# A change to a kernel

A Trainium2 kernel in raw Bass. Each change is traced through the code before it is run; then its result is given, and at the end why.

## The inputs

The reference program's inputs, by name, type and shape:

~~~text
x: float32 [16, 128, 256]
ctx_1024: float32 [16, 128, 256]
L0_attn_Q_w: float32 [16, 256, 64]
L0_attn_Q_b: float32 [16, 64]
L0_attn_K_w: float32 [16, 256, 64]
L0_attn_K_b: float32 [16, 64]
L0_attn_V_w: float32 [16, 256, 64]
L0_attn_V_b: float32 [16, 64]
L0_attn_O_w: float32 [16, 64, 256]
L0_attn_O_b: float32 [256]
L0_xattn_Wq: float32 [256, 1024]
L0_xattn_Wkv: float32 [256, 2048]
L0_xattn_Wout: float32 [1024, 256]
L0_xattn_bout: float32 [256]
L0_ffn_gate_w: float32 [8, 256]
L0_ffn_up_w: float32 [8, 256, 256]
L0_ffn_up_b: float32 [8, 256]
L0_ffn_down_w: float32 [8, 256, 256]
L0_ffn_down_b: float32 [8, 256]
L0_ffn_sh_up_w: float32 [256, 256]
L0_ffn_sh_up_b: float32 [256]
L0_ffn_sh_down_w: float32 [256, 256]
L0_ffn_sh_down_b: float32 [256]
~~~

## The kernel

This version passes the check below. Parts that the changes do not touch are left out, as marked.

~~~python
from contextlib import ExitStack
import concourse.bass as bass
from concourse import mybir
F32 = mybir.dt.float32
F32R = mybir.dt.float32r
U32 = mybir.dt.uint32
ALU = mybir.AluOpType
ACT = mybir.ActivationFunctionType
AX = mybir.AxisListType
P = 128
SEQS, S, D = 16, 128, 256
HEADS, DH = 16, 64
TOK = SEQS * S
KT = D // P
GROUP = 512
G = TOK // GROUP
GT = GROUP // P
QUADS = HEADS // 4
UNITS = QUADS * G
SLOTS = 2 * UNITS
SPQ = 2 * G
QW = 4 * DH
NX = 9
NE = 8
# ... lines 25 to 27 left out
INNER = HEADS * DH
IT = INNER // P
# ... lines 30 to 42 stand in the diff
            return st.enter_context(nc.sbuf_tensor(name, shape, dt))
        def sem(name):
            return st.enter_context(nc.semaphore(name))
        xt_hi = sb("xt_hi", [P, KT, TOK], F32R)
        xt_lo = sb("xt_lo", [P, KT, TOK], F32R)
        xacc = sb("xacc", [P, TOK // P, D])
        w_raw = sb("w_raw", [P, 4, KT, QW])
        w_hi = sb("w_hi", [P, 4, KT, QW], F32R)
        w_lo = sb("w_lo", [P, 4, KT, QW], F32R)
        qkv = sb("qkv", [P, 12 * GROUP])
        probs = sb("probs", [P, 2, 2, GROUP])
        probs_t = sb("probs_t", [P, 2, GROUP])
        ot_hi = sb("ot_hi", [P, 2, GROUP], F32R)
        ot_lo = sb("ot_lo", [P, 2, GROUP], F32R)
# ... lines 57 to 59 left out
        down_lo = sb("down_lo", [P, NX, KT * D], F32R)
        ex_raw = sb("ex_raw", [P, 2, KT * D])
# ... lines 62 to 74 stand in the diff
        eps = sb("eps", [P, 1])
        iota8 = sb("iota8", [P, GT, NE])
# ... lines 77 to 98 left out
        comb_f = sb("comb_f", [P, GT, NX])
        comb_t = sb("comb_t", [NX, GROUP])
# ... lines 101 to 115 stand in the diff
        hid_lo = [ot_lo[:, :, :], w_lo[:, 0:2, :, :].rearrange("p a k n -> p a (k n)")]
        bank = [st.enter_context(nc.psum_tensor(f"bank{i}", [P, GROUP], F32)) for i in range(8)]
        sc_bank = bank[0:2]
        tr_bank = bank[2:4]
        pv_bank = bank[4]
        pj_bank = bank[5:7]
# ... lines 122 to 137 stand in the diff
        qk_ready, v_ready, o_added = sem("qk_ready"), sem("v_ready"), sem("o_added")
        scores, masked, exped = sem("scores"), sem("masked"), sem("exped")
        rsum_ready, probs_ready = sem("rsum_ready"), sem("probs_ready")
        transposed, pt_a, pt_b = sem("transposed"), sem("pt_a"), sem("pt_b")
# ... lines 142 to 149 stand in the diff
        comb_tp, comb_t_ready = sem("comb_tp"), sem("comb_t_ready")
        bias_done, bias_used = sem("bias_done"), sem("bias_used")
        up_done, silu_done, hid_hi_done, hid_ready = sem("up_done"), sem("silu_done"), sem("hid_hi_done"), sem("hid_ready")
        down_done, down_used, y_ready = sem("down_done"), sem("down_used"), sem("y_ready")
        block = st.enter_context(nc.Block())
        def wait_apart(eng, semaphore, value, *more):
# ... lines 156 to 163 stand in the diff
            return pe.matmul(o, a_lo, b_hi, start=False, stop=last)
        class Slot:
            def __init__(s, t, pl):
# ... lines 167 to 177 left out
                s.evac_o = full or 2 <= p <= SLOTS + 1
                s.proj = full or p // 2 + 1 < UNITS
# ... lines 180 to 206 stand in the diff
                    src = w_quads[bass.ds(t, 1), :, part, :, :].rearrange("o p a k n -> (o p) a k n")
                    sp.dma_start(w_raw[:, part, :, :], src).then_inc(in_raw[i], 16)
                for e3 in range(EPQ):
                    e = t * EPQ + (e3 - EPQ)
                    for i in range(2):
                        src = w_experts[i, bass.ds(e, 1), :, :].rearrange("e p n -> (e p) n")
# ... lines 213 to 228 stand in the diff
            sp.wait_ge(out_done, 16 * G)
        @block.gpsimd
        def _(pool):
# ... lines 232 to 234 left out
            nc.gpsimd.affine_select(out=ident[:, :], in_=ident[:, :], compare_op=ALU.not_equal, fill=1.0, base=0,
                                    pattern=[[-1, P]], channel_multiplier=1).then_inc(consts_ready, 1)
            nc.gpsimd.affine_select(out=mask[:, :], in_=mask[:, :], compare_op=ALU.is_ge, fill=NEG, base=0,
# ... lines 238 to 260 stand in the diff
                    nc.gpsimd.tensor_tensor(hid_lo[e % 2], hid[e % 2], hid_hi[e % 2].bitcast(F32),
# ... lines 262 to 299 stand in the diff
                               xt_hi[:, k, slices(g, GROUP)], xt_lo[:, k, slices(g, GROUP)], k == 0, k == KT - 1)
                mm.then_inc(proj_qk, 1)
# ... lines 302 to 308 left out
            def project_o(half, o):
                for j in range(2):
                    tok = slices(half * 2 + j, P)
                    for k in range(KT):
# ... lines 313 to 335 stand in the diff
                            if s.static is None or s.static >= 4:
# ... lines 337 to 342 stand in the diff
                    if s.pp == 1 and f < 2 and s.proj:
                        pe.wait_ge(qk_ready, s.u(4, 4 + 3 + f))
                        if f == 0 and s.gn == 0:
                            pe.wait_ge(w_split[1], s.qn + 1)
                        project_v(f, s.gn, o)
# ... lines 348 to 353 stand in the diff
                            pe.wait_ge(ot_ready, s.u(2, 0))
# ... lines 355 to 357 left out
                def score(h):
                    if h == 0:
# ... lines 360 to 367 stand in the diff
                                       kt[s.ub][rows_h, s.pp, slices(j, P)], start=True, stop=True)
                    mm.then_inc(scores, 1)
                def turn(h):
                    pe.wait_ge(probs_ready, s.n(2, h - 1))
                    if s.static is None or s.static >= 2:
                        pe.wait_ge((pt_a, pt_b)[h], s.n(1, -1))
                    for j in range(GT):
                        mm = pe.transpose(tr_bank[h][:, slices(j, P)], probs[:, 1 - s.par, h, slices(j, P)], ident[:, :])
# ... lines 376 to 389 stand in the diff
                    pe.wait_ge(pt_b, s.n(1, 0))
                    pe.wait_ge(v_ready, s.u(2, 2 if s.pp == 1 else 0))
# ... lines 392 to 394 left out
                    for j in range(GT):
                        for h in range(2):
                            c = (1 - s.pp) * P + h * DH
                            mm = pe.matmul(pv_bank[slices(h, DH), slices(j, P)], vb[:, j, c:c + DH],
# ... lines 399 to 426 stand in the diff
                mm.then_inc(x2_tp, 1)
            def route(g):
                pe.wait_ge(x2_t_ready, g * 2 + 2)
                for j in range(GT):
                    for k in range(KT):
                        mm = pe.matmul(fr_bank[0][:, slices(j, NE)], x2_t[:, k, slices(j, P)], gate[:, k, :],
                                       start=(k == 0), stop=(k == KT - 1))
                mm.then_inc(logit_done, 1)
            def comb_turn(g):
                pe.wait_ge(comb_ready, g + 1)
                for j in range(GT):
                    mm = pe.matmul(fr_bank[1][0:NX, slices(j, P)], comb[:, j, :], ident[:, :], start=True, stop=True)
                mm.then_inc(comb_tp, 1)
            def bias(g):
                pe.wait_ge(comb_t_ready, g + 1)
                for j in range(GT):
                    mm = pe.matmul(fr_bank[j // 2][:, slices(j % 2, D)], comb_t[:, slices(j, P)], down_b[:, :],
                                   start=True, stop=True)
                    if j % 2 == 1:
                        mm.then_inc(bias_done, 1)
# ... lines 447 to 466 left out
            def down(g, e):
                pe.wait_ge(hid_ready, g * NX + (e + 1))
                for half in range(2):
# ... lines 470 to 474 left out
                    for j in (2 * half, 2 * half + 1):
                        for k in range(KT):
                            mm = three(pe, dn_bank[half][:, slices(j % 2, D)], hid_hi[e % 2][:, k, slices(j, P)],
                                       hid_lo[e % 2][:, k, slices(j, P)], down_hi[:, e, slices(k, D)],
# ... lines 479 to 523 stand in the diff
            act.wait_ge(in_cols, 16)
            for f in range(4):
                act.wait_ge(proj_qk, f + 1)
                take_qk(f, 0, 0, 0)
# ... lines 528 to 533 stand in the diff
                        wait_apart(act, proj_qk, s.u(4, 4 + f + 1))
# ... lines 535 to 538 left out
                def exps(h):
                    for j in range(GT):
                        act.wait_ge(masked, s.n(8, 4 * h + j + 1))
                        tile = probs[:, s.par, h, slices(j, P)]
# ... lines 543 to 574 stand in the diff
                    nc.scalar.activation(x2_t[:, k, :], fr_bank[k][:, :], ACT.Copy).then_inc(x2_t_ready, 1)
            def route_exp(g):
                act.wait_ge(shift_ready, g + 1)
                nc.scalar.activation(expd[:, :, :], shifted[:, :, :], ACT.Exp).then_inc(exp_ready, 1)
            def take_comb(g):
                act.wait_ge(comb_tp, g + 1)
                nc.scalar.activation(comb_t[:, :], fr_bank[1][0:NX, :], ACT.Copy).then_inc(comb_t_ready, 1)
            def hidden(g, e):
# ... lines 583 to 592 left out
                act.wait_ge(silu_done, g * (2 * NX) + (2 * e + 2))
                nc.scalar.activation(hid_hi[e % 2], hid[e % 2], ACT.Copy).then_inc(hid_hi_done, 1)
# ... lines 595 to 642 stand in the diff
                    for j in range(GT):
# ... lines 644 to 646 left out
                def normalise(h):
# ... lines 648 to 651 left out
                    nc.vector.tensor_tensor(tile, tile, rsum[:, h, :].unsqueeze(2).to_broadcast([P, GT, P]), ALU.mult
# ... lines 653 to 665 stand in the diff
                    dve.wait_ge(transposed, s.n(2, -1))
                    nc.vector.tensor_copy(probs_t[:, 0, :], tr_bank[0][:, :]).then_inc(pt_a, 1)
# ... lines 668 to 672 left out
                if s.front:
# ... lines 674 to 683 stand in the diff
                    wait(dve, dve_step, s.g * s.per_body + s.c)
# ... lines 685 to 698 left out
            def tile_of(g):
                def src(j):
# ... lines 701 to 706 stand in the diff
                ch.step(apply(tile_of(g), x1, mv, std, rstd))
                ch.step(nc.vector.tensor_tensor(x1, x1, bcast[:, D:2 * D].unsqueeze(1).to_broadcast([P, GT, D]),
                                                ALU.add))
            def add_cross(g):
# ... lines 711 to 719 stand in the diff
                apply(lambda j: x1[:, j, :], x2, mv, std, rstd).then_inc(x2_ready, 1)
            def split_x2(g):
                dve.wait_ge(x2_t_ready, g * 2 + 2)
                cols_g = bass.ds(g * GROUP, GROUP)
                ch.step(nc.vector.tensor_copy(xt_hi[:, :, cols_g], x2_t))
                nc.vector.tensor_tensor(xt_lo[:, :, cols_g], x2_t, xt_hi[:, :, cols_g].bitcast(F32), ALU.subtract
                                        ).then_inc(x2_split, 1)
# ... lines 727 to 774 left out
            def add_expert(g, e):
                for half in range(2):
                    dve.wait_ge(down_done, g * (2 * NX) + (2 * e + half + 1))
                    if e > 0:
                        dve.wait_ge(down_used, g * (2 * NX) + (2 * e - 1 + half))
                    for j in (2 * half, 2 * half + 1):
                        last = nc.vector.scalar_tensor_tensor(
                            out=yacc[:, j, :], in0=dn_bank[half][:, slices(j % 2, D)], scalar=comb_f[:, j, e:e + 1],
                            in1=yacc[:, j, :], op0=ALU.mult, op1=ALU.add)
                    last.then_inc(down_used, 1)
            def finish(g):
# ... lines 786 to 789 left out
                    dve.wait_ge(out_done, g * 16)
# ... lines 791 to 813 stand in the diff
                ffn_and_front(g, True)
            ffn_and_front(G - 1, False)
def kernel(**inputs):
# ... lines 817 to 820 left out
    def heads_in(w):
# ... lines 822 to 827 stand in the diff
    def by_partition(w):
# ... lines 829 to 845 stand in the diff
    nc = bacc.Bacc("TRN2", target_bir_lowering=False, num_devices=1)
    aps = {k: nc.dram_tensor(f"in_{k}", v.shape, F32, kind="ExternalInput").ap() for k, v in arrays.items()}
    out = nc.dram_tensor("out_0", (TOK, D), F32, kind="ExternalOutput").ap()
    decoder_program(nc, out=out, **aps)
    r = run_bass_kernel_spmd(nc, [{f"in_{k}": v for k, v in arrays.items()}], core_ids=[0])
    return r.results[0]["out_0"].reshape(SEQS, S, D)
~~~

## The check

Each version is built for the chip and then run in the instruction-level simulator with its race detector on. The run must end, and the outputs must be finite and agree with the reference within bounds. A version can fail by a data race, a semaphore race, a deadlock, NaN or inf, wrong values, a read of memory that it has not written, or a refusal by the build. The simulator fills memory that was never written with NaN and refuses most reads of bytes that still belong to an earlier tile.

## Change 1, to the kernel above

~~~diff
--- before.py
+++ after.py
@@ -30,13 +30,14 @@
 Q, K, V, O = range(4)
 PARTS = (slice(Q, V), slice(V, O), slice(O, O + 1))
 EPQ = NX // (QUADS - 1)
-X2_TURN = 4
-FRONT_STEPS = 27
-BODY_STEPS = 23
+LAG = 2
+CROSS, X2_TURN, ROUTE = 2, 5, 6
+FRONT_STEPS = 25
+BODY_STEPS = 22
 def slices(i, n):
     return slice(i * n, (i + 1) * n)
-def decoder_program(nc, x, ctx_in, w_quads, w_o, w_v, w_out, w_experts, w_gate, col_bias, row_bias,
-                    down_bias, out):
+def decoder_program(nc, x, x_t, ctx_t_in, w_quads, w_cross, w_experts, w_gate, col_bias, row_bias, down_bias,
+                    out):
     st = ExitStack()
     with st:
         def sb(name, shape, dt=F32):
@@ -62,13 +63,10 @@
         wvo = sb("wvo", [P, KT, D])
         gate = sb("gate", [P, KT, NE])
         cols = sb("cols", [P, 2 * IT + IT + 2 * NX])
-        rows = sb("rows", [1, 2 * D])
-        brow = sb("brow", [1, 2 * D])
         bcast = sb("bcast", [P, 2 * D])
         down_b = sb("down_b", [NX, D])
         ident = sb("ident", [P, P])
         mask = sb("mask", [P, P])
-        ones = sb("ones", [1, P])
         negmax = sb("negmax", [P, 2, 2, GT])
         sums = sb("sums", [P, 2, 2, GT])
         rsum = sb("rsum", [P, 2, GT])
@@ -101,15 +99,14 @@
         qt = [qkv[:, (2 * b) * GROUP:(2 * b + 2) * GROUP].rearrange("p (a n) -> p a n", a=2) for b in range(2)]
         kt = [qkv[:, (4 + 2 * b) * GROUP:(6 + 2 * b) * GROUP].rearrange("p (a n) -> p a n", a=2) for b in range(2)]
         vv = [qkv[:, (8 + 2 * b) * GROUP:(10 + 2 * b) * GROUP].rearrange("p (t n) -> p t n", t=GT) for b in range(2)]
-        wv_raw = qkv[:, 0:4 * GROUP].rearrange("p (k n) -> p k n", k=KT)
-        wv_t = qkv[:, 4 * GROUP:8 * GROUP].rearrange("p (i n) -> p i n", i=IT)
-        wout_raw = qkv[:, 8 * GROUP:12 * GROUP].rearrange("p (i n) -> p i n", i=IT)
-        wo_all = probs[:, :, :, :].rearrange("p a b n -> p (a b n)").rearrange("p (i n) -> p i n", i=IT)
-        def tile4(i):
-            return qkv[:, 2 * i * GROUP:2 * (i + 1) * GROUP].rearrange("p (t n) -> p t n", t=GT)
-        ctx_n, x1, x2, yacc = tile4(0), tile4(1), tile4(2), tile4(3)
-        ctx_t = qkv[:, 8 * GROUP:10 * GROUP].rearrange("p (k n) -> p k n", k=KT)
-        x2_t = qkv[:, 10 * GROUP:12 * GROUP].rearrange("p (k n) -> p k n", k=KT)
+        xt_raw = [xacc[:, slices(b, GT), :].rearrange("p t n -> p (t n)").rearrange("p (k n) -> p k n", k=KT)
+                  for b in range(G)]
+        w_flat = w_raw[:, :, :, :].rearrange("p a k n -> p (a k n)")
+        x1 = w_flat[:, 0:2 * GROUP].rearrange("p (t n) -> p t n", t=GT)
+        ctx_t = w_flat[:, 2 * GROUP:4 * GROUP].rearrange("p (k n) -> p k n", k=KT)
+        x2 = qkv[:, 0:2 * GROUP].rearrange("p (t n) -> p t n", t=GT)
+        x2_t = qkv[:, 4 * GROUP:6 * GROUP].rearrange("p (k n) -> p k n", k=KT)
+        yacc = qkv[:, 2 * GROUP:4 * GROUP].rearrange("p (t n) -> p t n", t=GT)
         hid = [probs[:, b, :, :] for b in range(2)]
         yout = probs_t[:, :, :].rearrange("p a n -> p (a n)").rearrange("p (t n) -> p t n", t=GT)
         hid_hi = [ot_hi[:, :, :], w_hi[:, 0:2, :, :].rearrange("p a k n -> p a (k n)")]
@@ -122,16 +119,17 @@
         up_bank = [bank[0:2], bank[2:4]]
         dn_bank = bank[4:6]
         fr_bank = bank[6:8]
+        in_xt = [sem(f"in_xt{b}") for b in range(G)]
         in_x = [sem(f"in_x{b}") for b in range(G)]
-        in_quad = sem("in_quad")
-        in_wo, in_cols, in_cross, in_small = sem("in_wo"), sem("in_cols"), sem("in_cross"), sem("in_small")
+        in_quad = [sem("in_quad_qk"), sem("in_quad_v"), sem("in_quad_o")]
+        in_cols, in_bcast, in_small, in_cross = sem("in_cols"), sem("in_bcast"), sem("in_small"), sem("in_cross")
         in_raw = [sem("in_raw_qk"), sem("in_raw_v"), sem("in_raw_o")]
         in_ex = [sem("in_up"), sem("in_down")]
         in_ctx, out_done = sem("in_ctx"), sem("out_done")
         consts_ready = sem("consts_ready")
         pool_step, pool_half = sem("pool_step"), sem("pool_half")
-        xt_psum, xt_hi_ready, xt_ready = sem("xt_psum"), sem("xt_hi_ready"), sem("xt_ready")
-        setup_pe, setup_act, setup_dve = sem("setup_pe"), sem("setup_act"), sem("setup_dve")
+        xt_hi_ready, xt_ready, x_ready = sem("xt_hi_ready"), sem("xt_ready"), sem("x_ready")
+        wvo_step, wvo_ready = sem("wvo_step"), sem("wvo_ready")
         w_split = [sem("w_split_qk"), sem("w_split_v"), sem("w_split_o")]
         ex_split = [sem("up_split"), sem("down_split")]
         proj_qk, proj_v, proj_o = sem("proj_qk"), sem("proj_v"), sem("proj_o")
@@ -142,8 +140,7 @@
         pv_done, ot_hi_ready, ot_ready = sem("pv_done"), sem("ot_hi_ready"), sem("ot_ready")
         var_ready, std_ready, dve_step = sem("var_ready"), sem("std_ready"), sem("dve_step")
         var3_ready, std3_ready = sem("var3_ready"), sem("std3_ready")
-        ctx_tp, ctx_t_ready, cross_done, cross_used = (sem("ctx_tp"), sem("ctx_t_ready"), sem("cross_done"),
-                                                       sem("cross_used"))
+        cross_done, cross_used = sem("cross_done"), sem("cross_used")
         x2_ready, x2_tp, x2_t_ready, x2_split = sem("x2_ready"), sem("x2_tp"), sem("x2_t_ready"), sem("x2_split")
         logit_done, shift_ready, exp_ready, comb_ready = (sem("logit_done"), sem("shift_ready"),
                                                           sem("exp_ready"), sem("comb_ready"))
@@ -156,8 +153,12 @@
             pairs = [(semaphore, value), *zip(more[::2], more[1::2])]
             pairs = [(s, v if isinstance(v, int) else eng.to_reg(v)) for s, v in pairs]
             eng.wait_ge(consts_ready, 3)
+            if eng is nc.scalar:
+                eng.wait_ge(in_cols, 16)
             for s, v in pairs:
                 eng.wait_ge(s, v)
+        def v_bias(s):
+            return cols[:, bass.ds(s.qo2 * 2 + (2 * IT + s.pp), 1)]
         def three(pe, o, a_hi, a_lo, b_hi, b_lo, first, last):
             pe.matmul(o, a_hi, b_hi, start=first, stop=False)
             pe.matmul(o, a_hi, b_lo, start=False, stop=False)
@@ -180,27 +181,42 @@
                 s.oproj = s.pp == 1 and (full or p >= 3)
                 s.gn = (pl // 2 + 1) % G
                 s.qn = t + (pl // 2 + 1) // G
+                s.qo2 = t + (pl // 2 - 1) // G
                 s.go = (pl // 2 - 1) % G
                 s.qo = t + (pl // 2 - 1) // G
             def n(s, per_slot, c):
                 return s.t * (SPQ * per_slot) + (s.pl * per_slot + c)
             def u(s, per_unit, c):
                 return s.t * (G * per_unit) + (s.pl // 2 * per_unit + c)
-        def all_slots(eng, emit):
+        def all_slots(eng, emit, behind={}):
             for p in range(3):
                 emit(Slot(0, p))
+                behind.get(p, lambda: None)()
             with eng.Fori(0, QUADS - 1) as t:
                 for pl in range(3, 3 + SPQ):
                     emit(Slot(t, pl))
             for pl in range(3, SPQ + 2):
                 emit(Slot(QUADS - 1, pl))
+                behind.get((QUADS - 1) * SPQ + pl, lambda: None)()
         @block.sync
         def _(sp):
+            def load_xt(b):
+                src = x_t[:, slices(b, GROUP)].rearrange("(k p) n -> p k n", p=P)
+                sp.dma_start(xt_raw[b], src).then_inc(in_xt[b], 16)
+            load_xt(0)
+            for i, part in enumerate(PARTS):
+                sp.dma_start(w_raw[:, part, :, :], w_quads[0, :, part, :, :]).then_inc(in_quad[i], 16)
+                if i < 2:
+                    load_xt(i + 1)
+            load_xt(3)
             for b in range(G):
+                if b > 0:
+                    sp.wait_ge(wvo_step, b)
+                sp.dma_start(ex_raw[:, :, :], w_cross[b]).then_inc(in_cross, 16)
+                sp.wait_ge(xt_ready, b + 1)
                 sp.dma_start(xacc[:, slices(b, GT), :], x[slices(b, GROUP), :].rearrange("(t p) d -> p t d", p=P)
                              ).then_inc(in_x[b], 16)
-                if b == 0:
-                    sp.dma_start(w_raw[:, :, :, :], w_quads[0]).then_inc(in_quad, 16)
+            sp.wait_ge(wvo_step, G)
             with sp.Fori(1, QUADS) as t:
                 for i, part in enumerate(PARTS):
                     sp.wait_ge(w_split[i], t)
@@ -213,16 +229,17 @@
                         sp.dma_start(ex_raw[:, i, :], src).then_inc(in_ex[i], 16)
                     wait_apart(sp, ex_split[0], e + 1, ex_split[1], e + 1)
             def load_ctx(g):
-                src = ctx_in[bass.ds(g * GROUP, GROUP), :].rearrange("(t p) d -> p t d", p=P)
-                sp.dma_start(ctx_n, src).then_inc(in_ctx, 16)
+                src = ctx_t_in[:, bass.ds(g * GROUP, GROUP)].rearrange("(k p) n -> p k n", p=P)
+                sp.dma_start(ctx_t, src).then_inc(in_ctx, 16)
             def store(g):
                 sp.wait_ge(y_ready, g + 1)
                 dst = out[bass.ds(g * GROUP, GROUP), :].rearrange("(t p) d -> p t d", p=P)
                 sp.dma_start(dst, yout).then_inc(out_done, 16)
-            sp.wait_ge(scores, 2 * SLOTS)
+            for i in range(3):
+                sp.wait_ge(w_split[i], QUADS)
             load_ctx(0)
             with sp.Fori(0, G - 1) as g:
-                sp.wait_ge(ctx_tp, g + 1)
+                sp.wait_ge(cross_done, g * 2 + 2)
                 load_ctx(g + 1)
                 store(g)
             store(G - 1)
@@ -238,23 +255,33 @@
                                     pattern=[[-1, P]], channel_multiplier=1).then_inc(consts_ready, 1)
             nc.gpsimd.iota(iota8[:, :, :], pattern=[[0, GT], [1, NE]], base=0, channel_multiplier=0,
                            allow_small_or_imprecise_dtypes=True).then_inc(consts_ready, 1)
+            pool.wait_ge(in_bcast, 16)
+            for b in range(G):
+                tile = xacc[:, slices(b, GT), :]
+                pool.wait_ge(in_x[b], 16)
+                nc.gpsimd.tensor_tensor(tile, tile, bcast[:, 0:D].unsqueeze(1).to_broadcast([P, GT, D]), ALU.add
+                                        ).then_inc(x_ready, 1)
             def split(hi, lo, raw, half, done):
                 nc.gpsimd.tensor_copy(hi, raw).then_inc(half, 1)
                 pool.wait_ge(half, done[1])
                 nc.gpsimd.tensor_tensor(lo, raw, hi.bitcast(F32), ALU.subtract).then_inc(done[0], 1)
             steps_per_quad = len(PARTS) + 2 * EPQ
+            def split_part(t, i, step):
+                wait_apart(pool, in_raw[i], t * 16, (proj_qk, proj_v, proj_o)[i], t * (G * (4, 2, 2)[i]))
+                part = PARTS[i]
+                split(w_hi[:, part, :, :], w_lo[:, part, :, :], w_raw[:, part, :, :], pool_half,
+                      (w_split[i], (t - 1) * steps_per_quad + step))
             with pool.Fori(1, QUADS) as t:
-                for i, part in enumerate(PARTS):
-                    wait_apart(pool, in_raw[i], t * 16, (proj_qk, proj_v, proj_o)[i], t * (G * (4, 2, 2)[i]))
-                    split(w_hi[:, part, :, :], w_lo[:, part, :, :], w_raw[:, part, :, :], pool_half,
-                          (w_split[i], t * steps_per_quad + (i + 1 - steps_per_quad)))
+                split_part(t, 0, 1)
+                split_part(t, 1, 2)
                 for e3 in range(EPQ):
                     for i, (hi, lo) in enumerate(((up_hi, up_lo), (down_hi, down_lo))):
                         e = t * EPQ + (e3 - EPQ)
                         wait_apart(pool, in_ex[i], e * 16 + 16)
                         split(hi[:, bass.ds(e, 1), :].rearrange("p e n -> p (e n)"),
                               lo[:, bass.ds(e, 1), :].rearrange("p e n -> p (e n)"), ex_raw[:, i, :], pool_half,
-                              (ex_split[i], t * steps_per_quad + (len(PARTS) + 2 * e3 + i + 1 - steps_per_quad)))
+                              (ex_split[i], (t - 1) * steps_per_quad + (2 * e3 + i + 3)))
+                split_part(t, 2, steps_per_quad)
             with pool.Fori(0, G) as g:
                 for e in range(NX):
                     pool.wait_ge(hid_hi_done, g * NX + (e + 1))
@@ -262,38 +289,6 @@
                                             ALU.subtract).then_inc(hid_ready, 1)
         @block.tensor
         def _(pe):
-            pe.wait_ge(consts_ready, 1)
-            for b in range(G):
-                pe.wait_ge(in_x[b], 16)
-                for k in range(KT):
-                    for j in range(GT):
-                        mm = pe.transpose(bank[b * KT + k][:, slices(j, P)], xacc[:, b * GT + j, slices(k, P)],
-                                          ident[:, :])
-                    mm.then_inc(xt_psum, 1)
-            pe.wait_ge(in_cross, 32)
-            for f in range(IT // 2):
-                pe.wait_ge(xt_ready, f + 1)
-                for i in range(2 * f, 2 * f + 2):
-                    for k in range(KT):
-                        mm = pe.transpose(bank[f][:, (i % 2) * D + k * P:(i % 2) * D + (k + 1) * P],
-                                          wv_raw[:, k, slices(i, P)], ident[:, :])
-                mm.then_inc(setup_pe, 1)
-            pe.wait_ge(in_cols, 16)
-            pe.wait_ge(in_wo, 16)
-            pe.wait_ge(xt_ready, 5)
-            for i in range(IT):
-                mm = pe.matmul(bank[4][0:1, 0:D], cols[:, 2 * IT + i:2 * IT + i + 1], wo_all[:, i, :],
-                               start=(i == 0), stop=(i == IT - 1))
-            mm.then_inc(setup_pe, 1)
-            pe.wait_ge(setup_act, IT // 2)
-            pe.wait_ge(xt_ready, 7)
-            for m in range(KT):
-                for i in range(IT):
-                    mm = pe.matmul(bank[6][:, slices(m, D)], wv_t[:, i, slices(m, P)], wout_raw[:, i, :],
-                                   start=(i == 0), stop=(i == IT - 1))
-            mm.then_inc(setup_pe, 1)
-            pe.wait_ge(setup_dve, 2)
-            pe.matmul(bank[5][:, :], ones[0:1, :], brow[0:1, :], start=True, stop=True).then_inc(setup_pe, 1)
             def project_qk(part, pair, g, o):
                 for k in range(KT):
                     mm = three(pe, o, w_hi[:, part, k, slices(pair, P)], w_lo[:, part, k, slices(pair, P)],
@@ -313,23 +308,28 @@
                         mm = three(pe, o[:, slices(j, D)], ot_hi[:, k, tok], ot_lo[:, k, tok],
                                    w_hi[:, O, k, :], w_lo[:, O, k, :], k == 0, k == KT - 1)
                 mm.then_inc(proj_o, 1)
-            pe.wait_ge(xt_ready, G * KT)
+            pe.wait_ge(xt_ready, 1)
             pe.wait_ge(w_split[0], 1)
             for f in range(4):
-                if f == 0:
-                    pe.wait_ge(setup_dve, 3)
-                elif f == 1:
-                    pe.wait_ge(setup_act, IT // 2 + 1)
-                else:
+                if f >= 2:
                     pe.wait_ge(qk_ready, f - 1)
                 project_qk((Q, K)[f // 2], f % 2, 0, pj_bank[f % 2][:, :])
             for f in range(2):
                 pe.wait_ge(qk_ready, 3 + f)
                 pe.wait_ge(w_split[1], 1)
                 project_v(f, 0, pj_bank[f][:, :])
+            pe.wait_ge(consts_ready, 3)
+            def cross_weights(r):
+                pe.wait_ge(in_cross, 16 * (r + 1))
+                for i in range(2):
+                    for m in range(KT):
+                        mm = pe.matmul(bank[7][:, slices(m, D)], ex_raw[:, 0, i * D + m * P:i * D + (m + 1) * P],
+                                       ex_raw[:, 1, slices(i, D)], start=(r == 0 and i == 0 and m == 0),
+                                       stop=(r == G - 1 and i == 1), skip_group_check=True)
+                mm.then_inc(wvo_step, 1)
             def slot(s):
                 def fill(f):
-                    o = pj_bank[f % 2][:, :]
+                    o = pj_bank[0 if s.static == SLOTS + 1 else f % 2][:, :]
                     if s.pp == 0 and s.proj:
                         if f < 2:
                             pe.wait_ge(v_ready, s.u(2, f + 1))
@@ -337,6 +337,8 @@
                                 pe.wait_ge(o_added, s.u(2, f - 3))
                         else:
                             pe.wait_ge(qk_ready, s.u(4, 4 + f - 1))
+                        if f == 0 and s.static is not None and s.gn > 0:
+                            pe.wait_ge(xt_ready, s.gn + 1)
                         if f == 0 and s.gn == 0:
                             pe.wait_ge(w_split[0], s.qn + 1)
                         project_qk((Q, K)[f // 2], f % 2, s.gn, o)
@@ -348,6 +350,8 @@
                     if s.oproj and f >= 2:
                         if s.proj:
                             pe.wait_ge(v_ready, s.u(2, 2 + f - 1))
+                        elif s.static == SLOTS + 1 and f == 3:
+                            pe.wait_ge(o_added, s.u(2, -1))
                         else:
                             pe.wait_ge(o_added, s.u(2, f - 1 - 4))
                         if f == 2:
@@ -360,8 +364,6 @@
                         pe.wait_ge(qk_ready, s.u(4, 4))
                     if s.first > 0 or s.static is None:
                         pe.wait_ge(masked, s.n(8, -4 + 4 * h))
-                    elif h == 0:
-                        pe.wait_ge(setup_act, IT // 2)
                     for j in range(GT):
                         rows_h = slices(h, DH)
                         mm = pe.matmul(sc_bank[h][:, slices(j, P)], qt[s.ub][rows_h, s.pp, slices(j, P)],
@@ -376,14 +378,14 @@
                     mm.then_inc(transposed, 1)
                 if s.front:
                     score(0)
+                if s.back:
+                    turn(0)
                 fill(0)
                 if s.back:
-                    turn(0)
+                    turn(1)
                 if s.front:
                     score(1)
                 fill(1)
-                if s.back:
-                    turn(1)
                 fill(2)
                 if s.back:
                     pe.wait_ge(pt_a, s.n(1, 0))
@@ -399,28 +401,26 @@
                                            probs_t[:, h, slices(j, P)], start=True, stop=True)
                     mm.then_inc(pv_done, 1)
                 fill(3)
-            all_slots(pe, slot)
-            def ctx_turn(g):
-                pe.wait_ge(in_ctx, g * 16 + 16)
+            def cross(g, half):
+                if half == 0:
+                    pe.wait_ge(in_ctx, g * 16 + 16)
+                    pe.wait_ge(wvo_ready, 1)
                 if isinstance(g, int) and g == 0:
-                    pe.wait_ge(o_added, 2 * UNITS)
+                    o = fr_bank[1]
+                    if half == 1:
+                        pe.wait_ge(cross_used, 1)
                 else:
+                    o = fr_bank[half]
                     pe.wait_ge(bias_used, g * 2)
-                for k in range(KT):
-                    for j in range(GT):
-                        mm = pe.transpose(fr_bank[k][:, slices(j, P)], ctx_n[:, j, slices(k, P)], ident[:, :])
-                mm.then_inc(ctx_tp, 1)
-            def cross(g):
-                pe.wait_ge(setup_act, IT // 2 + 1)
-                pe.wait_ge(ctx_t_ready, g * 2 + 2)
-                for j in range(GT):
+                for j in range(2):
                     for k in range(KT):
-                        mm = pe.matmul(fr_bank[j // 2][:, slices(j % 2, D)], ctx_t[:, k, slices(j, P)], wvo[:, k, :],
+                        mm = pe.matmul(o[:, slices(j, D)], ctx_t[:, k, slices(2 * half + j, P)], wvo[:, k, :],
                                        start=(k == 0), stop=(k == KT - 1))
-                    if j % 2 == 1:
-                        mm.then_inc(cross_done, 1)
+                mm.then_inc(cross_done, 1)
             def x2_turn(g):
                 pe.wait_ge(x2_ready, g + 1)
+                if isinstance(g, int) and g == 0:
+                    pe.wait_ge(o_added, 2 * UNITS - 2)
                 for k in range(KT):
                     for j in range(GT):
                         mm = pe.transpose(fr_bank[k][:, slices(j, P)], x2[:, j, slices(k, P)], ident[:, :])
@@ -479,45 +479,48 @@
                                        down_lo[:, e, slices(k, D)], k == 0, k == KT - 1)
                     mm.then_inc(down_done, 1)
             def ffn_and_front(g, front):
-                bias(g)
-                up(g, 0)
-                for e in range(1, NX):
-                    if front and e - 1 in front_pe:
-                        front_pe[e - 1](g + 1)
-                    up(g, e)
-                    down(g, e - 1)
-                down(g, NX - 1)
-            front_pe = {0: ctx_turn, 1: cross, X2_TURN: x2_turn, X2_TURN + 1: route, X2_TURN + 3: comb_turn}
-            for step in front_pe.values():
-                step(0)
+                for e in range(NX + LAG):
+                    if e < NX:
+                        up(g, e)
+                    if e == 1:
+                        comb_turn(g)
+                    if e == 2:
+                        bias(g)
+                    if e >= LAG:
+                        down(g, e - LAG)
+                    if front and e == CROSS:
+                        cross(g + 1, 0)
+                        cross(g + 1, 1)
+                    if front and e == X2_TURN:
+                        x2_turn(g + 1)
+                    if front and e == ROUTE:
+                        route(g + 1)
+            all_slots(pe, slot, {0: lambda: cross_weights(0), 1: lambda: cross_weights(1),
+                                 2: lambda: (cross_weights(2), cross_weights(3)),
+                                 27: lambda: cross(0, 0), 28: lambda: cross(0, 1), 31: lambda: x2_turn(0),
+                                 32: lambda: route(0)})
             ffn_and_front(0, True)
             with pe.Fori(1, G - 1) as g:
                 ffn_and_front(g, True)
             ffn_and_front(G - 1, False)
         @block.scalar
         def _(act):
-            act.dma_start(wo_all, w_o.rearrange("(i p) n -> p i n", p=P)).then_inc(in_wo, 16)
             act.dma_start(cols[:, :], col_bias).then_inc(in_cols, 16)
-            act.dma_start(wv_raw, w_v.rearrange("(k p) n -> p k n", p=P)).then_inc(in_cross, 16)
-            act.dma_start(wout_raw, w_out.rearrange("(i p) n -> p i n", p=P)).then_inc(in_cross, 16)
-            act.dma_start(rows[:, :], row_bias).then_inc(in_small, 16)
+            act.dma_start(bcast[:, :], row_bias.partition_broadcast(P)).then_inc(in_bcast, 16)
             act.dma_start(down_b[:, :], down_bias).then_inc(in_small, 16)
             act.dma_start(gate[:, :, :], w_gate).then_inc(in_small, 16)
-            for f in range(G * KT):
-                act.wait_ge(xt_psum, f + 1)
-                nc.scalar.activation(xt_hi[:, f % KT, slices(f // KT, GROUP)], bank[f][:, :], ACT.Copy
-                                     ).then_inc(xt_hi_ready, 1)
-            for f in range(IT // 2):
-                act.wait_ge(setup_pe, f + 1)
-                nc.scalar.activation(wv_t[:, 2 * f:2 * f + 2, :], bank[f][:, :].rearrange("p (i n) -> p i n", i=2),
-                                     ACT.Copy).then_inc(setup_act, 1)
-            act.wait_ge(setup_pe, IT // 2 + 2)
-            nc.scalar.activation(wvo[:, :, :], bank[6][:, :].rearrange("p (k n) -> p k n", k=KT), ACT.Copy
-                                 ).then_inc(setup_act, 1)
+            def split_xt(b):
+                act.wait_ge(in_xt[b], 16)
+                nc.scalar.activation(xt_hi[:, :, slices(b, GROUP)], xt_raw[b], ACT.Copy).then_inc(xt_hi_ready, 1)
+            split_xt(0)
             def take_qk(f, g, quad, ub):
                 dst = (qt, kt)[f // 2][ub][:, f % 2, :]
                 b = cols[:, bass.ds(quad * 2 + ((f // 2) * IT + f % 2), 1)]
                 nc.scalar.activation(dst, pj_bank[f % 2][:, :], ACT.Identity, bias=b).then_inc(qk_ready, 1)
+            def take_wvo():
+                act.wait_ge(wvo_step, G)
+                nc.scalar.activation(wvo[:, :, :], bank[7][:, :].rearrange("p (k n) -> p k n", k=KT), ACT.Copy
+                                     ).then_inc(wvo_ready, 1)
             def take_v(f, ub):
                 nc.scalar.activation(vv[ub][:, 2 * f:2 * f + 2, :],
                                      pj_bank[f][:, :].rearrange("p (j n) -> p j n", j=2), ACT.Copy).then_inc(v_ready, 1)
@@ -528,6 +531,8 @@
             for f in range(2):
                 act.wait_ge(proj_v, f + 1)
                 take_v(f, 0)
+            for b in range(1, G):
+                split_xt(b)
             def slot(s):
                 def take(f):
                     if s.pp == 0 and s.proj:
@@ -543,32 +548,29 @@
                         nc.scalar.activation(tile, tile, ACT.Exp, scale=-1.0, bias=negmax[:, s.par, h, j:j + 1],
                                              accum_out=sums[:, s.par, h, j:j + 1]).then_inc(exped, 1)
                 if s.evac_o:
-                    act.wait_ge(pv_done, s.n(1, -1))
+                    waits = (pv_done, s.n(1, -1))
                     if s.pp == 0 and (s.static is None or s.static >= 4):
-                        act.wait_ge(proj_o, s.u(2, -2))
-                    nc.scalar.activation(ot_hi[:, s.pp, :], pv_bank[:, :], ACT.Copy).then_inc(ot_hi_ready, 1)
+                        waits += (proj_o, s.u(2, -2))
+                    wait_apart(act, *waits)
+                    nc.scalar.activation(ot_hi[:, s.pp, :], pv_bank[:, :], ACT.Identity, bias=v_bias(s)
+                                         ).then_inc(ot_hi_ready, 1)
                 if s.front:
                     exps(0)
                 take(0)
+                if s.back:
+                    act.wait_ge(transposed, s.n(2, 0))
+                    nc.scalar.activation(probs_t[:, 1, :], tr_bank[1][:, :], ACT.Copy).then_inc(pt_b, 1)
                 if s.front:
                     exps(1)
                 take(1)
-                if s.back:
-                    act.wait_ge(transposed, s.n(2, 0))
-                    nc.scalar.activation(probs_t[:, 1, :], tr_bank[1][:, :], ACT.Copy).then_inc(pt_b, 1)
                 take(2)
                 take(3)
-            all_slots(act, slot)
             def root1(g):
                 act.wait_ge(var_ready, g * 2 + 1)
                 nc.scalar.activation(std[:, :], mv[:, :, 1], ACT.Sqrt, bias=eps[:, 0:1]).then_inc(std_ready, 1)
             def root2(g):
                 act.wait_ge(var_ready, g * 2 + 2)
                 nc.scalar.activation(std[:, :], mv[:, :, 1], ACT.Sqrt, bias=eps[:, 0:1]).then_inc(std_ready, 1)
-            def take_ctx(g):
-                act.wait_ge(ctx_tp, g + 1)
-                for k in range(KT):
-                    nc.scalar.activation(ctx_t[:, k, :], fr_bank[k][:, :], ACT.Copy).then_inc(ctx_t_ready, 1)
             def take_x2(g):
                 act.wait_ge(x2_tp, g + 1)
                 for k in range(KT):
@@ -595,48 +597,48 @@
             def ffn_and_front(g, front):
                 for e in range(NX):
                     hidden(g, e)
-                    if front:
-                        for step in front_act.get(e, ()):
-                            step(g + 1)
+                    if e == 1:
+                        take_comb(g)
+                    if front and e == 2:
+                        root1(g + 1)
+                    if front and e == CROSS + 1:
+                        root2(g + 1)
+                    if front and e == X2_TURN:
+                        take_x2(g + 1)
+                    if front and e == ROUTE:
+                        route_exp(g + 1)
                 act.wait_ge(var3_ready, g + 1)
                 nc.scalar.activation(std3[:, :], mv3[:, :, 1], ACT.Sqrt, bias=eps[:, 0:1]).then_inc(std3_ready, 1)
-            front_act = {0: (root1, take_ctx), 2: (root2,), X2_TURN: (take_x2,), X2_TURN + 1: (route_exp,),
-                         X2_TURN + 3: (take_comb,)}
-            for steps in front_act.values():
-                for step in steps:
-                    step(0)
+            all_slots(act, slot, {2: take_wvo, 28: lambda: root1(0), 29: lambda: root2(0), 31: lambda: take_x2(0),
+                                  33: lambda: route_exp(0)})
             ffn_and_front(0, True)
             with act.Fori(1, G - 1) as g:
                 ffn_and_front(g, True)
             ffn_and_front(G - 1, False)
         @block.vector
         def _(dve):
-            nc.vector.memset(ones[:, :], 1.0).then_inc(dve_step, 1)
             nc.vector.memset(eps[:, :], EPS).then_inc(dve_step, 1)
             nc.vector.memset(comb[:, :, :], 1.0).then_inc(dve_step, 1)
-            dve.wait_ge(in_quad, 16)
-            for i, part in enumerate(PARTS):
+            def split_xt(b):
+                dve.wait_ge(xt_hi_ready, b + 1)
+                hi = xt_hi[:, :, slices(b, GROUP)]
+                nc.vector.tensor_tensor(xt_lo[:, :, slices(b, GROUP)], xt_raw[b], hi.bitcast(F32),
+                                        ALU.subtract).then_inc(xt_ready, 1)
+            def split_part(i):
+                part = PARTS[i]
+                dve.wait_ge(in_quad[i], 16)
                 nc.vector.tensor_copy(w_hi[:, part, :, :], w_raw[:, part, :, :]).then_inc(dve_step, 1)
-                dve.wait_ge(dve_step, 4 + i)
+                dve.wait_ge(dve_step, 3 + i)
                 nc.vector.tensor_tensor(w_lo[:, part, :, :], w_raw[:, part, :, :], w_hi[:, part, :, :].bitcast(F32),
                                         ALU.subtract).then_inc(w_split[i], 1)
-            for f in range(G * KT):
-                dve.wait_ge(xt_hi_ready, f + 1)
-                hi = xt_hi[:, f % KT, slices(f // KT, GROUP)]
-                nc.vector.tensor_tensor(xt_lo[:, f % KT, slices(f // KT, GROUP)], bank[f][:, :], hi.bitcast(F32),
-                                        ALU.subtract).then_inc(xt_ready, 1)
-            dve.wait_ge(in_small, 48)
-            dve.wait_ge(setup_pe, IT // 2 + 1)
-            nc.vector.tensor_tensor(brow[:, 0:D], bank[4][0:1, 0:D], rows[:, 0:D], ALU.add).then_inc(setup_dve, 1)
-            nc.vector.tensor_copy(brow[:, D:2 * D], rows[:, D:2 * D]).then_inc(setup_dve, 1)
-            dve.wait_ge(setup_pe, IT // 2 + 3)
-            nc.vector.tensor_copy(bcast[:, :], bank[5][:, :]).then_inc(setup_dve, 1)
-            dve.wait_ge(setup_dve, 3)
-            nc.vector.tensor_tensor(xacc[:, :, :], xacc[:, :, :],
-                                    bcast[:, 0:D].unsqueeze(1).to_broadcast([P, TOK // P, D]), ALU.add
-                                    ).then_inc(setup_dve, 1)
+            split_xt(0)
+            split_part(0)
+            split_part(1)
+            split_xt(1)
+            split_part(2)
+            split_xt(2)
+            split_xt(3)
             dve.wait_ge(consts_ready, 3)
-            dve.wait_ge(setup_dve, 4)
             def slot(s):
                 def mask_and_max(h):
                     wait_apart(dve, scores, s.n(2, h + 1))
@@ -653,13 +655,17 @@
                                             ).then_inc(probs_ready, 1)
                 def add_o(half):
                     dve.wait_ge(proj_o, s.u(2, half - 1))
+                    if half == 0 and s.static is None:
+                        dve.wait_ge(x_ready, s.go + 1)
+                    o = pj_bank[0 if s.static == SLOTS + 1 else half]
                     tile = xacc[:, s.go * GT + 2 * half:s.go * GT + 2 * half + 2, :]
-                    nc.vector.tensor_tensor(tile, pj_bank[half][:, :].rearrange("p (j n) -> p j n", j=2), tile,
+                    nc.vector.tensor_tensor(tile, o[:, :].rearrange("p (j n) -> p j n", j=2), tile,
                                             ALU.add).then_inc(o_added, 1)
                 if s.evac_o:
                     dve.wait_ge(ot_hi_ready, s.n(1, -1))
-                    nc.vector.tensor_tensor(ot_lo[:, s.pp, :], pv_bank[:, :], ot_hi[:, s.pp, :].bitcast(F32),
-                                            ALU.subtract).then_inc(ot_ready, 1)
+                    nc.vector.scalar_tensor_tensor(out=ot_lo[:, s.pp, :], in0=pv_bank[:, :], scalar=v_bias(s),
+                                                   in1=ot_hi[:, s.pp, :].bitcast(F32), op0=ALU.add,
+                                                   op1=ALU.subtract).then_inc(ot_ready, 1)
                 if s.front:
                     mask_and_max(0)
                 if s.back:
@@ -674,10 +680,9 @@
                     normalise(1)
                 if s.oproj:
                     add_o(1)
-            all_slots(dve, slot)
             class Chain:
                 per_body = BODY_STEPS
-                c, g = 6, 0
+                c, g = 5, 0
                 def step(s, ins, wait=lambda eng, semaphore, value: eng.wait_ge(semaphore, value)):
                     s.c += 1
                     ins.then_inc(dve_step, 1)
@@ -701,6 +706,8 @@
                     return xacc[:, bass.ds(g * GT + j, 1), :].rearrange("p t n -> p (t n)")
                 return src
             def norm1_stats(g):
+                if isinstance(g, int) and g == 0:
+                    dve.wait_ge(o_added, 2 * (UNITS - G + 1))
                 statistics(tile_of(g), stats, mv, var_ready)
             def norm1(g):
                 dve.wait_ge(std_ready, g * 2 + 1)
@@ -711,9 +718,10 @@
                 for half in range(2):
                     dve.wait_ge(cross_done, g * 2 + (half + 1))
                     tile = x1[:, 2 * half:2 * half + 2, :]
-                    last = nc.vector.tensor_tensor(tile, fr_bank[half][:, :].rearrange("p (j n) -> p j n", j=2), tile,
-                                                   ALU.add)
-                ch.step(last)
+                    o = fr_bank[1 if isinstance(g, int) and g == 0 else half]
+                    nc.vector.tensor_tensor(tile, o[:, :].rearrange("p (j n) -> p j n", j=2), tile, ALU.add
+                                            ).then_inc(cross_used, 1)
+                dve.wait_ge(cross_used, g * 2 + 2)
                 statistics(lambda j: x1[:, j, :], stats, mv, var_ready)
             def norm2(g):
                 dve.wait_ge(std_ready, g * 2 + 2)
@@ -791,23 +799,32 @@
                 apply(lambda j: yacc[:, j, :], yout, mv3, std3, rstd3).then_inc(y_ready, 1)
             def ffn_and_front(g, front):
                 ch.g, ch.c = g, FRONT_STEPS
+                if front:
+                    norm1_stats(g + 1)
                 start_y(g)
-                for e in range(NX):
-                    if front:
-                        for step in front_dve.get(e, ()):
-                            step(g + 1)
-                    add_expert(g, e)
+                if front:
+                    norm1(g + 1)
+                for e in range(LAG, NX + LAG):
+                    add_expert(g, e - LAG)
+                    if front and e == CROSS:
+                        add_cross(g + 1)
+                    if front and e == CROSS + 1:
+                        norm2(g + 1)
+                    if front and e == X2_TURN:
+                        split_x2(g + 1)
+                    if front and e == ROUTE:
+                        best_two(g + 1)
+                    if front and e == ROUTE + 1:
+                        weigh(g + 1)
                 finish(g)
                 if front:
-                    ch.per_body == ch.c - FRONT_STEPS or fail(ch.c - FRONT_STEPS)
+                    ch.c - FRONT_STEPS == BODY_STEPS or fail(ch.c - FRONT_STEPS)
             def fail(n):
                 raise ValueError(f"{n} steps of VectorE per group")
-            front_dve = {0: (norm1_stats, norm1), 1: (add_cross, norm2), X2_TURN + 1: (split_x2,),
-                         X2_TURN + 2: (best_two,), X2_TURN + 3: (weigh,)}
+            all_slots(dve, slot, {27: lambda: norm1_stats(0), 28: lambda: norm1(0), 29: lambda: add_cross(0),
+                                  30: lambda: norm2(0), 32: lambda: split_x2(0),
+                                  33: lambda: (best_two(0), weigh(0))})
             dve.wait_ge(o_added, 2 * UNITS)
-            for steps in front_dve.values():
-                for step in steps:
-                    step(0)
             ch.c == FRONT_STEPS or fail(ch.c)
             ffn_and_front(0, True)
             with dve.Fori(1, G - 1) as g:
@@ -822,6 +839,8 @@
         return w.reshape(QUADS, 4, KT, P, DH).transpose(0, 3, 2, 1, 4).reshape(QUADS, P, KT, QW)
     w_o = a["L0_attn_O_w"].reshape(INNER, D)
     o_quads = w_o.reshape(QUADS, KT, P, D).transpose(0, 2, 1, 3)
+    w_v_t = a["L0_xattn_Wkv"][:, INNER:].T
+    w_out = a["L0_xattn_Wout"]
     up = np.concatenate([a["L0_ffn_up_w"], a["L0_ffn_sh_up_w"][None]])
     down = np.concatenate([a["L0_ffn_down_w"], a["L0_ffn_sh_down_w"][None]])
     up_b = np.concatenate([a["L0_ffn_up_b"], a["L0_ffn_sh_up_b"][None]])
@@ -829,17 +848,17 @@
         return w.reshape(NX, KT, P, D).transpose(0, 2, 1, 3).reshape(NX, P, KT * D)
     arrays = {
         "x": a["x"].reshape(TOK, D),
-        "ctx_in": a["ctx_1024"].reshape(TOK, D),
+        "x_t": a["x"].reshape(TOK, D).T,
+        "ctx_t_in": a["ctx_1024"].reshape(TOK, D).T,
         "w_quads": np.stack([heads_in(a["L0_attn_Q_w"]), heads_in(a["L0_attn_K_w"]), heads_in(a["L0_attn_V_w"]),
                              o_quads], axis=2),
-        "w_o": w_o,
-        "w_v": a["L0_xattn_Wkv"][:, INNER:],
-        "w_out": a["L0_xattn_Wout"],
+        "w_cross": np.concatenate([w_v_t.reshape(4, 1, 2, P, D), w_out.reshape(4, 1, 2, P, D)], axis=1
+                                  ).transpose(0, 3, 1, 2, 4).reshape(4, P, 2, 2 * D),
         "w_experts": np.stack([by_partition(up), by_partition(down)]),
         "w_gate": a["L0_ffn_gate_w"].T.reshape(KT, P, NE).transpose(1, 0, 2),
         "col_bias": np.concatenate([a[f"L0_attn_{n}_b"].reshape(IT, P).T for n in "QKV"]
                                    + [up_b.reshape(2 * NX, P).T], axis=1),
-        "row_bias": np.concatenate([a["L0_attn_O_b"], a["L0_xattn_bout"]])[None],
+        "row_bias": np.concatenate([a["L0_attn_O_b"], a["L0_xattn_bout"]]),
         "down_bias": np.concatenate([a["L0_ffn_down_b"], a["L0_ffn_sh_down_b"][None]]),
     }
     arrays = {k: np.ascontiguousarray(v) for k, v in arrays.items()}
~~~

### Trace

1. The hunks in order.
- Constants: adds `LAG`, `CROSS`, `ROUTE`; changes `X2_TURN`, `FRONT_STEPS` 25, `BODY_STEPS` 22; new inputs `x_t`, `ctx_t_in`, `w_cross`.
- Buffers: drops `rows`, `brow`, `ones`. `xt_raw` lies on `xacc`; `x1`, `ctx_t` on `w_raw`; `x2`, `x2_t`, `yacc` on `qkv`.
- Semaphores: `in_xt`, `in_quad` lists, `in_bcast`, `x_ready`, `wvo_step`, `wvo_ready`, `cross_used` rule; removes the setup and `ctx_tp` ones.
- `wait_apart` gains `in_cols` for ScalarE; `Slot` gains `qo2`; `all_slots` gains `behind`.
- SP: new load order, `w_cross` through `ex_raw`, transposed context.
- GpSimd: bias add into `xacc`; the O split moves to the end of each quad.
- TensorE: setup removed, `cross_weights` on `bank[7]`, turns moved in `slot`, `cross(g, half)`, lagged FFN, first-group steps between slots 27 and 33.
- ScalarE: `split_xt`, `take_wvo`, V bias in `ot_hi`, front steps behind slots.
- VectorE: `split_xt`, `split_part`, `add_o` changes, per-half `cross_used`, front steps behind slots.
- Host: arrays match the new inputs.

2. Step counts. `eps` and `comb` memsets give `dve_step` 2; the part copies make it 3, 4, 5 and the waits are `3 + i`. `Chain.c` starts at 5. `add_cross` loses one `ch.step`, so the front goes from 27 - 6 = 21 to 20 = 25 - 5, and the body from 23 to 22. These agree.

3. Pool counts. With 9 splits per quad, steps 1, 2, 3 to 8, 9 give `pool_half` targets (t-1)*9+1 through t*9 in issue order. Does moving the O split starve SP? SP in trip t=2 waits `w_split[2]` at 2, which Pool reaches after the experts of t=1; those loads were issued by SP in its own trip 1. No cycle.

4. Start-up. SP loads `w_cross[b]` once `wvo_step` is b; PE raises it behind slots 0, 1, 2, 2. `xacc` block b is overwritten only after `sp.wait_ge(xt_ready, b + 1)`, and that VectorE subtraction follows ScalarE's read through `xt_hi_ready`. Pool waits `in_x[b]` for all four before splitting quad 1; `in_x[3]` needs `wvo_step` 3, which needs only slots 0 to 2. Slot 3's `add_o` waits `x_ready` 1. This part advances.

5. `cross_weights` in `bank[7]`: only r=0, i=0, m=0 has start. That clears the bits of the whole 2 KiB bank, as the Trainium skill's PSUM page says, so m=1's first write overwrites and later ones add. No second clear comes, so both halves accumulate correctly.

6. Aliases. `x1` is `w_flat[0:1024]`, the Q and K parts. `norm1(0)` writes it behind VectorE slot 28; quad 3's projection had waited `w_split[0]` 4, and scores of slot 24 on follow it, so the bytes are free. `ctx_t` takes V and O, and SP waits all three `w_split` at 4. `x2` is `qt[0]`, last used by slots 28 and 29; `norm2(0)` comes behind slot 30, after VectorE has met slot 29's scores. These hold.

7. Banks at the end. `fr_bank[0]` is `bank[6]`, also `pj_bank[1]`. `x2_turn(0)` waits `o_added` 30, and slot 33 uses `pj_bank[0]` for both halves, with the second waiting `s.u(2, -1)` = 24 + 8 - 1 = 31. This is ordered.

8. Since `fr_bank[0]` is not free, `cross(0, ·)` puts both halves in `fr_bank[1]`. Who frees it between the halves? On TensorE: `27: lambda: cross(0, 0), 28: lambda: cross(0, 1)`. Inside: `if half == 1: pe.wait_ge(cross_used, 1)`. The only increment is in `add_cross`: `ALU.add).then_inc(cross_used, 1)`. On VectorE that sits at `29: lambda: add_cross(0)`.

9. `all_slots` emits the slot first and then its extra: `emit(Slot(QUADS - 1, pl))`, then `behind.get((QUADS - 1) * SPQ + pl, ...)`. With pl = 4 the key is 28 and with pl = 5 it is 29. TensorE's order is therefore slot 28, `cross(0, 1)`, slot 29. VectorE's order is slot 28, `norm1(0)`, slot 29, `add_cross(0)`.

10. Can VectorE finish slot 29 without TensorE's slot 29? Slot 29 is a front slot (attention has 32), so it runs `mask_and_max(0)`, which does `wait_apart(dve, scores, s.n(2, h + 1))`. With t=3, pl=5: 3*16 + 10 + 1 = 59. TensorE has raised `scores` twice per slot for slots 0 to 28, which is 58. The 59th comes from `score(0)` in its slot 29, behind the wait in `cross(0, 1)`.

11. Could anything else meet that wait? `cross_used` starts at 0 and no other printed line increments it; the old uses are replaced by this one and the name belongs to `add_cross`. VectorE's earlier extras do advance: `norm1_stats(0)` waits `o_added` 26, reached in slot 27, and `norm1(0)` gets `std_ready` from `root1(0)` behind ScalarE's slot 28. So VectorE reaches slot 29 and stops at scores 59, while TensorE stops at `cross_used` 1. Both streams are in order, so the cycle holds on every schedule.

12. Remaining places. The removed `dve.wait_ge(in_small, 48)` was the printed wait for the `gate` and `down_b` loads, and no new line waits on `in_small`. `route(0)` would read `gate` behind slot 32 with only `x2_t_ready` ahead. ScalarE issues the `gate` load after those of `cols` and `bcast`, so waits on `in_cols` and `in_bcast` do not cover it. Nothing printed orders that read. The VectorE read of `cols` through `v_bias` is covered by `ot_hi_ready`, since ScalarE waited `in_cols`.

13. Lagged FFN. TensorE does `down(g, 0)` after `up(g, 2)` and `bias(g)`; VectorE's `start_y(g)` needs `bias_done`, and `norm1(g + 1)` needs `root1` after `hidden(g, 2)`, which needs no VectorE expert step in the printed lines. The inner waits of `up` and `hidden` are left out. No cycle shows there.

14. Weighing. Two faults are found. The unwaited `gate` load is read behind slot 32, which TensorE never reaches. The cycle at slot 28 is certain and is met first: TensorE waits for `cross_used` 1, VectorE for `scores` 59. The forecast is a deadlock, with a race report the lesser possibility.

Verdict before the run: it deadlocks (chance of passing: 3 in 100).

### Result

The version deadlocked.

~~~text
DeadlockException: Deadlock detected!
simulate(): machine quiescent with 46 timeline(s) still parked — deadlock:
  core 0 I-1517: parked on SemWait { wait: SyncWait { sync_type: semaphore, id: 158, ant_name: Some("cross_used"), wait_mode: sem_ge_imm, wait_value: Some(1), wait_reg: None }, receive_overhead_ns: 29 }
  core 0 I-349: parked on SemWait { wait: SyncWait { sync_type: semaphore, id: 173, ant_name: Some("hid_hi_done"), wait_mode: sem_ge_reg, wait_value: None, wait_reg: Some("Pool_tmp_346") }, receive_overhead_ns: 35 }
  core 0 I-3768: parked on SemWait { wait: SyncWait { sync_type: semaphore, id: 142, ant_name: Some("masked"), wait_mode: sem_ge_imm, wait_value: Some(233), wait_reg: None }, receive_overhead_ns: 8 }
[cut]
~~~

## Trying a fix

Steps 8 to 10 found it: I-1517 is `cross(0, 1)`, parked at `cross_used` 1; I-3768, at `masked` 233 = 29*8 + 1, is ScalarE's `exps(0)` in slot 29. TensorE must emit slot 29 first. Step 12's missing `in_small` wait is mended too, at 2*16 = 32.

~~~diff
--- before.py
+++ after.py
@@ -320,4 +320,5 @@
                 project_v(f, 0, pj_bank[f][:, :])
             pe.wait_ge(consts_ready, 3)
+            pe.wait_ge(in_small, 32)
             def cross_weights(r):
                 pe.wait_ge(in_cross, 16 * (r + 1))
@@ -498,5 +499,5 @@
             all_slots(pe, slot, {0: lambda: cross_weights(0), 1: lambda: cross_weights(1),
                                  2: lambda: (cross_weights(2), cross_weights(3)),
-                                 27: lambda: cross(0, 0), 28: lambda: cross(0, 1), 31: lambda: x2_turn(0),
+                                 27: lambda: cross(0, 0), 29: lambda: cross(0, 1), 31: lambda: x2_turn(0),
                                  32: lambda: route(0)})
             ffn_and_front(0, True)
~~~

With `cross(0, 1)` behind slot 29, VectorE can finish that slot, read the first half and raise `cross_used`. ScalarE's `root2(0)` then gets its variance, and TensorE enters slot 30 without needing VectorE's slot 30. The `in_small` wait counts both remaining loads, already issued by ScalarE, so it adds no cycle. The left-out lines and the untested lagged tail could still hide a race or a wrong value. Chance of passing: 85 in 100.

The patched version passed the check.

The run confirms that the patched version ends with correct outputs; it was not run on a chip. Moving `cross(0, 1)` cures the cycle. "TensorE must emit slot 29 first" is too strong: VectorE could instead add the first half behind slot 28. The `in_small` wait was not tested alone, and left-out lines are unseen. It stands before slot 0; the head of `route` would also do, since `route(0)` comes before the first `bias`.

## Why change 1 failed

The rule is that a step hung behind a slot may wait only for what the other engines can supply without anything that the waiting engine issues after the wait. It comes from the in-order streams and from `all_slots`, which calls `emit(Slot(...))` before the extra. Before the change `cross(0)` and `add_cross(0)` came after all slots, and each half had its own `fr_bank`, so on TensorE no wait stood between the halves.

The `gate` load has its own rule: here its read needs an ordered wait on its load's semaphore. VectorE's `in_small` wait at 48 gave it before, and TensorE followed through `setup_dve`.

A chip would hang too: by the code each of the two waits needs an increment that stands behind the other wait, in the other engine's stream, and the debugging page names unsatisfiable semaphore waits as a cause of hangs.

The trace in hindsight. The forecast was right. Steps 8 to 11 decided it and hold. One clause of step 11 is a guess: "the old uses are replaced by this one". No removed line of the change shows a use of `cross_used` beyond its declaration; the printed increment alone carries the argument. Step 13 leans on left-out waits of `up` and `hidden`; the failing run never reached them, and the patched version ran through them and passed. The second fault of step 12, the unwaited `gate` load, was not reached in the failing run either. The patched version adds `pe.wait_ge(in_small, 32)`, matching the two remaining loads at 16 each, so no run shows what the missing wait would have done.

To carry over. When steps are hung behind numbered slots on several in-order engines, check for each wait in such a step that its increment on the other engine does not come after a slot whose own input the waiting engine issues only later.
